# A change to a kernel

A Trainium2 kernel in raw Bass. Each change is traced through the code before it is run; then its result is given, and at the end why.

## The inputs

From the reference program:

~~~python
kernel_name = 'mk_gnn_preln_d1_gnn_r8_af5081'
_drawn_inputs = setup_inputs
def setup_inputs(seed: int=0):
    np.random.seed(seed)
    _w = jnp.asarray
    def _rec_inputs():
        import jax
        import jax.numpy as jnp
        _gk = jax.random.key(seed)
        x = -0.000202 + 1 * jax.random.normal(jax.random.fold_in(_gk, 1), (12500, 128), jnp.float32)
        src = jax.random.randint(jax.random.fold_in(_gk, 2), (200000,), 0, 12500, jnp.int32)
        dst = jax.random.randint(jax.random.fold_in(_gk, 3), (200000,), 0, 12500, jnp.int32)
        _o = jnp.argsort(dst, stable=True)
        src = src[_o]
        dst = dst[_o]
        return (x, src, dst)
    x, src, dst = _rec_inputs()
    def _L0_gnn_setup():
        import jax, jax.numpy as jnp
        import numpy as np
        N, E, F, H, L = (6250, 75000, 128, 128, 5)
        key = jax.random.key(seed)
        ks = jax.random.split(key, 16)
        s = 1.0 / np.sqrt(H)
        u = lambda k, shape: jax.random.uniform(k, shape, jnp.float32, -s, s)
        return {'x': jax.random.normal(ks[0], (N, F), jnp.float32), 'edge_index': jax.random.randint(ks[1], (2, E), 0, N, jnp.int64), 'enc_w1': u(ks[2], (H, F)), 'enc_b1': u(ks[3], (H,)), 'enc_w2': u(ks[4], (H, H)), 'enc_b2': u(ks[5], (H,)), 'conv_w': u(ks[6], (L, H, H)), 'gru_wih': u(ks[7], (3 * H, H)), 'gru_whh': u(ks[8], (3 * H, H)), 'gru_bih': u(ks[9], (3 * H,)), 'gru_bhh': u(ks[10], (3 * H,)), 'dec_w1': u(ks[11], (H, H)), 'dec_b1': u(ks[12], (H,)), 'dec_w2': u(ks[13], (F, H)), 'dec_b2': u(ks[14], (F,))}
    _L0_gnn_all = _L0_gnn_setup()
    _L0_gnn_in = {k: v for k, v in _L0_gnn_all.items() if k in ('enc_w1', 'enc_b1', 'enc_w2', 'enc_b2', 'conv_w', 'gru_wih', 'gru_whh', 'gru_bih', 'gru_bhh', 'dec_w1', 'dec_b1', 'dec_w2', 'dec_b2')}
    del _L0_gnn_all
    return {'x': x, 'src': src, 'dst': dst, 'L0_gnn_enc_w1': _L0_gnn_in['enc_w1'], 'L0_gnn_enc_b1': _L0_gnn_in['enc_b1'], 'L0_gnn_enc_w2': _L0_gnn_in['enc_w2'], 'L0_gnn_enc_b2': _L0_gnn_in['enc_b2'], 'L0_gnn_conv_w': _L0_gnn_in['conv_w'], 'L0_gnn_gru_wih': _L0_gnn_in['gru_wih'], 'L0_gnn_gru_whh': _L0_gnn_in['gru_whh'], 'L0_gnn_gru_bih': _L0_gnn_in['gru_bih'], 'L0_gnn_gru_bhh': _L0_gnn_in['gru_bhh'], 'L0_gnn_dec_w1': _L0_gnn_in['dec_w1'], 'L0_gnn_dec_b1': _L0_gnn_in['dec_b1'], 'L0_gnn_dec_w2': _L0_gnn_in['dec_w2'], 'L0_gnn_dec_b2': _L0_gnn_in['dec_b2']}
def setup_inputs(seed=0):
    import zlib
    import numpy as np
    out = dict(_drawn_inputs(seed))
    spreads = {}
    factors = {'L0_gnn_enc_w1': 3.444,
     'L0_gnn_enc_b1': 5.835,
     'L0_gnn_enc_w2': 3.867,
     'L0_gnn_enc_b2': 9.198,
     'L0_gnn_conv_w': 4.2,
     'L0_gnn_gru_wih': 2.715,
     'L0_gnn_gru_whh': 21.298,
     'L0_gnn_gru_bih': 200.0,
     'L0_gnn_gru_bhh': 200.0,
     'L0_gnn_dec_b1': 8.0,
     'L0_gnn_dec_b2': 4.985}
    for name, (base, spread) in spreads.items():
        noise = np.random.default_rng([zlib.crc32(name.encode()), seed]).standard_normal(out[name].shape)
        drawn = base * np.exp(spread * noise) if base else spread * noise
        out[name] = jnp.asarray(drawn.astype(out[name].dtype))
    for name, factor in factors.items():
        out[name] = (out[name] * factor).astype(out[name].dtype)
    return out
~~~

## The kernel

This version passes the check below. Parts that the changes do not touch are left out, as marked.

~~~python
from contextlib import ExitStack
import concourse.bass as bass
from concourse import mybir
P = 128
F32 = mybir.dt.float32
BF16 = mybir.dt.bfloat16
FP16 = mybir.dt.float16
FP8 = mybir.dt.float8e4
I32 = mybir.dt.int32
ALU = mybir.AluOpType
ACT = mybir.ActivationFunctionType
AX_X = mybir.AxisListType.X
N_NODES = 12500
N_EDGES = 200000
LAYERS = 5
H = 128
EPS = 1e-5
CHUNK = 512
J = CHUNK // P
CHUNKS = -(-N_NODES // CHUNK)
LAST = CHUNKS - 1
LAST_J = -(-(N_NODES - LAST * CHUNK) // P)
NODES_PAD = LAST * CHUNK + LAST_J * P
BLOCKS = NODES_PAD // P
TILES = -(-N_EDGES // P)
GT = 8
GROUPS = -(-TILES // GT)
GROUP_NODES = NODES_PAD // GROUPS
TILE_NODES = GROUP_NODES // GT
MARGIN = 64
TILE_WINDOW = TILE_NODES + 2 * MARGIN
WINDOW = GROUP_NODES + 2 * MARGIN
OLD = WINDOW - GROUP_NODES
STEPS = CHUNK // GROUP_NODES
ITER_TILES = STEPS * GT
TAIL_GROUPS = GROUPS - LAST * STEPS
SLOTS = 4
TILE_COLS = CHUNKS * ITER_TILES
AGG_COLS = (GROUPS - 1) * GROUP_NODES + WINDOW
QUARTER = 96
HALF = 2 * QUARTER
STRIP = 2 * HALF
STRIPS = LAST // 2
DENSE = STRIPS * STRIP
DENSE_CHUNKS = DENSE // CHUNK
BURST = DENSE_CHUNKS + STRIPS
SUB = 16
SUBS = HALF // SUB
Q_SUBS = QUARTER // SUB
SUB_TILES = 4
ALL_SUBS = LAST * SUBS
KEYS = BLOCKS * SUB
PIECES = 4
PARTS = STEPS
SPLITS = 3
COUNT_SCALE = 0.25
SQUARES_LIMIT = (16 * COUNT_SCALE) ** 2
PICK = SUB_TILES * 3
FIRST_COLS = -(-TILE_COLS // P)
def cuts(n, parts):
    return [(n * i + parts - 1) // parts for i in range(parts + 1)]
PIECE_AT = cuts(BLOCKS, PIECES)
PART_AT = cuts(BLOCKS, PARTS)
PART_BLOCKS = max(b - a for a, b in zip(PART_AT, PART_AT[1:]))
PIECE_BLOCKS = max(b - a for a, b in zip(PIECE_AT, PIECE_AT[1:]))
assert GROUP_NODES * GROUPS == NODES_PAD and GROUPS % SLOTS == 0 and STEPS == 2 * SLOTS and TAIL_GROUPS == SLOTS
assert MARGIN + NODES_PAD <= AGG_COLS and MARGIN <= GROUP_NODES and TILE_NODES * GT == GROUP_NODES
assert DENSE_CHUNKS * CHUNK == DENSE and KEYS < 2048 and PIECE_BLOCKS * SUB <= CHUNK and SUBS % 2 == 0
assert STEPS * (LAST - BURST) == LAST and SUB_TILES * P * COUNT_SCALE < 240
W_ENC1, W_ENC2, W_IH, W_HH, W_DEC1, W_DEC2, W_CONV = 0, 1, 2, 5, 8, 9, 10
W_BLOCKS = W_CONV + LAYERS
B_ENC1, B_ENC2, B_IH, B_HH, B_DEC1 = 0, 1, 2, 5, 8
B_COLS = 9
R, Z, N = 0, 1, 2
DUMP_ROWS = P
G_STEPS = 10
N_LOADS = 7
PREP_LIMITS, PREP_OUTSIDE, PREP_STATS, PREP_BUILD = 9, 14, 25, 38
KEY_STEPS = 5
def tiles_of(c, s):
    return min(GT, TILES - (c * STEPS + s) * GT) if isinstance(c, int) else GT
def wait(engine, semaphore, value):
    if not isinstance(value, int) or value > 0:
        engine.wait_ge(semaphore, value)
class Counts:
    def __init__(self, layer, dense):
        self.layer, self.dense = layer, dense
        self.v = layer * CHUNKS
        skip = DENSE_CHUNKS * STEPS - 1
        self.group = layer * GROUPS - (skip * layer if dense else 0)
        first = DENSE_CHUNKS - 1
# ... lines 92 to 97 left out
        before = total * self.layer - (skipped * self.layer if self.dense else 0)
# ... lines 99 to 101 left out
def gnn(nc, x, src, dst, dst_next, firsts, weights, biases, dec_b2, out):
    table = [nc.dram_tensor(f"table{i}", (NODES_PAD, H), F32, kind="Internal").ap() for i in range(2)]
    states = nc.dram_tensor("states", (CHUNKS, P, CHUNK), F32, kind="Internal").ap()
    adjacency = nc.dram_tensor("adjacency", (4 * STRIPS, P, BLOCKS * QUARTER // 2), BF16, kind="Internal").ap()
    sums = nc.dram_tensor("sums", (NODES_PAD + DUMP_ROWS, H), F32, kind="Internal").ap()
    def chunk_rows(rows, c, j):
        if j == J:
            return rows[0:LAST * CHUNK, :].rearrange("(c j p) f -> c p j f", p=P, j=J)[c, :, :, :]
        return rows[LAST * CHUNK:NODES_PAD, :].rearrange("(j p) f -> p j f", p=P)
    def by_tile(tile, j):
        return tile[:, 0:j * H].rearrange("p (j f) -> p j f", f=H)
    ctx = ExitStack()
    with ctx:
        def sb(name, shape, dt=F32):
            return ctx.enter_context(nc.sbuf_tensor(name, shape, dt))
        def ps(name):
            return ctx.enter_context(nc.psum_tensor(name, [P, CHUNK], F32))
        def sem(name):
            return ctx.enter_context(nc.semaphore(name))
        agg = sb("agg", [P, AGG_COLS])
# ... lines 122 to 142 left out
        h_old = [sb("h_old0", [P, CHUNK]), sb("h_old1", [P, CHUNK])]
        gate_r = sb("gate_r", [P, CHUNK])
        gate_z = sb("gate_z", [P, CHUNK])
        pre_n = sb("pre_n", [P, CHUNK])
        gate_n = sb("gate_n", [P, CHUNK])
        diff = sb("diff", [P, CHUNK])
        h_new = sb("h_new", [P, CHUNK])
        table_stage = sb("table_stage", [P, CHUNK])
        x_stage = sb("x_stage", [P, CHUNK])
        relu_h, decT, out_stage = gate_r, diff, table_stage
        m_in = [table_stage, x_stage]
        mean = sb("mean", [P, BLOCKS])
        rstd = sb("rstd", [P, BLOCKS])
# ... lines 156 to 215 left out
        r_ps, z_ps, hn_ps, in_ps = ps("r_ps"), ps("z_ps"), ps("hn_ps"), ps("in_ps")
# ... lines 217 to 245 left out
        agg_added = sem("agg_added")
        h_loaded = [sem("h_loaded0"), sem("h_loaded1")]
# ... lines 248 to 250 left out
        gru = sem("gru")
# ... lines 252 to 270 left out
        strip_out = sem("strip_out")
# ... lines 272 to 291 left out
        def wblock(k):
            return w[:, k * H:(k + 1) * H]
# ... lines 294 to 303 left out
                with engine.Else():
                    for layer in range(1, LAYERS):
                        dense(Counts(layer, True))
        def old_state(k, c, paired):
            if not paired:
                return 0, 16 * (k.v + c + 1)
            evens, odds = (CHUNKS + 1) // 2, CHUNKS // 2
            return (c % 2, 16 * ((CHUNKS + (k.layer - 1) * evens if c % 2 == 0 else (k.layer - 1) * odds) + c // 2 + 1))
        @block.sync
        def _(sp):
            sp.dma_start(x_rows[:, 0:NODES_PAD].rearrange("p (k f) -> p k f", f=H),
                         x.rearrange("(k p) f -> p k f", p=P)).then_inc(x_loaded, 16)
            def store_state(u, c, j, ready, count):
                sp.wait_ge(ready, count)
                sp.dma_start(states[c, :, 0:j * P], h_new[:, 0:j * P]).then_inc(state_stored, 16)
            def store_table(t, u, c, j):
                sp.wait_ge(table_out, u + 1)
                sp.dma_start(chunk_rows(table[t], c, j), by_tile(table_stage, j)).then_inc(table_stored, 16)
            def store_out(c, j):
                wait(sp, out_ready, c)
                sp.dma_start(by_tile(x_stage, j), chunk_rows(x, c, j)).then_inc(x_again, 16)
                sp.wait_ge(out_ready, c + 1)
                sp.dma_start(chunk_rows(out, c, j), by_tile(out_stage, j)).then_inc(out_stored, 16)
            def encoded(c, j):
                store_state(c, c, j, h0_ready, c + 1)
                store_table(0, c, c, j)
# ... lines 330 to 332 left out
            def load_old(v, c, j, buffer, used):
                wait(sp, gru, 5 * (v - used) + 3)
                sp.dma_start(h_old[buffer][:, 0:j * P], states[c, :, 0:j * P]).then_inc(h_loaded[buffer], 16)
            def finish(layer, v, c, j):
                if layer < LAYERS - 1:
                    store_state(v + CHUNKS, c, j, gru, 5 * v + 5)
                    store_table((layer + 1) % 2, v + CHUNKS, c, j)
                else:
                    store_out(c, j)
            def pick(c, u):
                for q in range(u * Q_SUBS, (u + 1) * Q_SUBS):
                    first = sp.value_load(start_i[0:1, bass.ds(c * SUBS + q, 1)], min_val=0, max_val=TILE_COLS - SUB_TILES)
                    sp.dma_start(picked[:, q * PICK:(q + 1) * PICK],
                                 edge_info[:, bass.ds(first * 3, PICK)]).then_inc(picked_loaded[u], 16)
            def store_quarter(c, u):
                sp.wait_ge(adj_out, (c * 2 + (u + 1)) * (Q_SUBS * PIECES))
# ... lines 349 to 382 left out
            def dense(k):
                def load_part(i, p):
                    wait(sp, part_used, (k.layer - 1) * STRIPS * PARTS + i * PARTS + (p - 1))
                    a, e = PART_AT[p], PART_AT[p + 1]
                    rows = adjacency.rearrange("(i h) p e -> i p h e", h=4)[i, :, :, a * QUARTER // 2:e * QUARTER // 2]
                    sp.dma_start(strip_part[:, p % 2, :, 0:(e - a) * QUARTER].bitcast(BF16), rows).then_inc(part_loaded[p % 2], 16)
# ... lines 389 to 396 left out
                    sp.wait_ge(adj_stored[u], 16 * LAST)
                load_part(0, 0)
                load_part(0, 1)
                rows = list(range(CHUNKS))
                each = -(-CHUNKS // (PARTS - 1))
                for p in range(2, PARTS + 1):
                    for c in rows[(p - 2) * each:(p - 1) * each]:
                        load_rows(c, J if c < LAST else LAST_J)
                    if p < PARTS:
                        load_part(0, p)
                with sp.Fori(1, STRIPS) as i:
                    for p in range(PARTS):
                        load_part(i, p)
                v = k.v
                load_old(v, 0, J, 0, 1)
                load_old(v + 1, 1, J, 1, 2)
                with sp.Fori(0, (LAST - 2) // 2) as i:
                    for odd in range(2):
                        c = i * 2 + odd
                        finish(k.layer, c + v, c, J)
                        load_old(c + (v + 2), c + 2, J, odd, 2)
                finish(k.layer, v + LAST - 2, LAST - 2, J)
                load_old(v + LAST, LAST, LAST_J, 0, 2)
                finish(k.layer, v + LAST - 1, LAST - 1, J)
                finish(k.layer, v + LAST, LAST, LAST_J)
            def general():
                def one_chunk(layer, c, j):
                    v = c + layer * CHUNKS
                    wait(sp, gru, 5 * (v - 1) + 3)
                    sp.sem_inc(turns[3], 1)
                    wait(sp, g_turned, v)
                    sp.dma_start(h_old[0][:, 0:j * P], states[c, :, 0:j * P]).then_inc(h_loaded[0], 16)
                    sp.dma_start(by_tile(sum_rows, j), chunk_rows(sums[0:NODES_PAD, :], c, j)).then_inc(g_rows, 16)
                    finish(layer, v, c, j)
                for layer in range(LAYERS):
                    sp.wait_ge(state_stored, 16 * CHUNKS * (layer + 1))
                    sp.wait_ge(g_zeros, layer + 1)
                    sp.dma_start(sums.rearrange("(p r) f -> p (r f)", p=P), agg[:, 0:NODES_PAD + DUMP_ROWS]).then_inc(g_cleared, 16)
                    sp.wait_ge(g_scattered, 16 * TILES * (layer + 1))
                    one_chunk(layer, 0, J)
                    with sp.Fori(1, LAST) as c:
                        one_chunk(layer, c, J)
                    one_chunk(layer, LAST, LAST_J)
# ... lines 440 to 494 left out
            def dense(k):
                pool.wait_ge(table_stored, 16 * CHUNKS * (k.layer + 1))
                gather_half(k, DENSE_CHUNKS - 1, 1, [STEPS - 1])
                with pool.Fori(DENSE_CHUNKS, LAST) as c:
                    both_halves(k, c)
                tail(k)
            def general():
                def one_tile(layer, t):
                    wait(pool, g_scattered, 16 * (layer * TILES + t))
                    pool.sem_inc(turns[0], 1)
                    nc.gpsimd.tensor_copy(tile_src[:, :], src_all[:, bass.ds(t, 1)]).then_inc(g_src, 1)
                    pool.wait_ge(g_src, layer * TILES + t + 1)
                    pool.sem_inc(turns[0], 1)
                    nc.gpsimd.indirect_dma_start(tile_messages, None, table[layer % 2],
                                                 bass.IndirectOffsetOnAxis(ap=tile_src[:, 0:1], axis=0)).then_inc(g_gathered, 16)
                    pool.wait_ge(g_step, G_STEPS * (layer * TILES + t + 1))
                    pool.sem_inc(turns[0], 1)
                    nc.gpsimd.indirect_dma_start(sums, bass.IndirectOffsetOnAxis(ap=tile_index[:, 0:1], axis=0),
                                                 tile_sums, None, compute_op=ALU.add).then_inc(g_scattered, 16)
                for layer in range(LAYERS):
                    pool.wait_ge(table_stored, 16 * CHUNKS * (layer + 1))
                    pool.wait_ge(g_cleared, 16 * (layer + 1))
                    one_tile(layer, 0)
                    with pool.Fori(1, TILES) as t:
                        one_tile(layer, t)
# ... lines 520 to 527 left out
        def _(act):
# ... lines 529 to 551 left out
            def gates(v, j):
                n = j * P
                act.wait_ge(gates_ps, 4 * v + 1)
                wait(act, gru, 5 * v)
                nc.scalar.activation(gate_r[:, 0:n], r_ps[:, 0:n], ACT.Sigmoid, bias=b_rz[:, R:R + 1]).then_inc(gates_rz, 1)
                act.wait_ge(gates_ps, 4 * v + 2)
                nc.scalar.activation(gate_z[:, 0:n], z_ps[:, 0:n], ACT.Sigmoid, bias=b_rz[:, Z:Z + 1]).then_inc(gates_rz, 1)
            def candidate(v, j):
                n = j * P
                act.wait_ge(gru, 5 * v + 2)
                nc.scalar.activation(gate_n[:, 0:n], pre_n[:, 0:n], ACT.Tanh, bias=b[:, B_IH + N:B_IH + N + 1]).then_inc(cand, 1)
            def make_table(v, c, j):
                n = j * P
                act.wait_ge(table_sum, v + (CHUNKS + 1))
                act.wait_ge(table_stored, 16 * (v + CHUNKS))
                nc.scalar.activation(table_stage[:, 0:n], table_ps[:, 0:n], ACT.Copy).then_inc(table_out, 1)
            def decode(v, c, j):
                n = j * P
                act.wait_ge(gru, 5 * v + 5)
                wait(act, dec1_done, c)
                nc.scalar.activation(relu_h[:, 0:n], h_new[:, 0:n], ACT.Relu).then_inc(relu_ready, 1)
                act.wait_ge(dec1_done, c + 1)
                wait(act, dec2_done, c)
                nc.scalar.activation(decT[:, 0:n], table_ps[:, 0:n], ACT.Relu, bias=b[:, B_DEC1:B_DEC1 + 1]).then_inc(decT_ready, 1)
                act.wait_ge(dec_biased, c + 1)
                nc.scalar.activation(out_stage[:, 0:n], out_stage[:, 0:n], ACT.Sigmoid).then_inc(dec_sig, 1)
            def chunk(layer, v, c, j):
                gates(v, j)
                candidate(v, j)
                (make_table if layer < LAYERS - 1 else decode)(v, c, j)
            def all_chunks(layer):
                v = layer * CHUNKS
                with act.Fori(0, LAST) as c:
                    chunk(layer, c + v, c, J)
                chunk(layer, v + LAST, LAST, LAST_J)
# ... lines 587 to 622 left out
            def dense(k):
                def split(n, c, odd, j):
                    rows = bass.ds(c * J, j)
                    act.wait_ge(m_loaded[odd], loads_of(k, c, odd))
                    wait(act, part_used, (k.layer - 1) * STRIPS * PARTS)
                    nc.scalar.activation(parts[:, rows, 0, :], by_tile(m_in[odd], j), ACT.Copy).then_inc(split_act, 1)
                    act.wait_ge(split_dve, 2 * n + 1)
                    nc.scalar.activation(parts[:, rows, 1, :], by_tile(diff, j), ACT.Copy).then_inc(split_act, 1)
                n = (k.layer - 1) * CHUNKS
                with act.Fori(0, LAST // 2) as i:
                    split(i * 2 + n, i * 2, 0, J)
                    split(i * 2 + (n + 1), i * 2 + 1, 1, J)
                split(n + LAST, LAST, 0, LAST_J)
                with act.Fori(0, STRIPS) as i:
                    act.wait_ge(part_used, (i + ((k.layer - 1) * STRIPS + 1)) * PARTS)
                    nc.scalar.activation(agg[:, bass.ds(i * STRIP + MARGIN, STRIP)], strip_ps[:, 0:STRIP], ACT.Copy,
                                         scale=1 / COUNT_SCALE).then_inc(strip_out, 1)
                all_chunks(k.layer)
            def general():
                for layer in range(LAYERS):
                    all_chunks(layer)
            choose(act, general, gathering, dense)
        @block.vector
        def _(dve):
# ... lines 647 to 749 left out
            def select_next(k, c, s, end):
                if s + 1 < STEPS:
                    if not (isinstance(c, int) and c == LAST and s + 1 >= end):
                        select(k, c, s + 1)
                else:
                    stage(k, c + 1)
                    select(k, c + 1, 0)
            def add(k, c, s, first=False):
                at = c * CHUNK + s * GROUP_NODES
                g = c * STEPS + (k.group + s)
                part = agg_ps[s % 2]
                dve.wait_ge(summed, g + 1)
                wait(dve, agg_added, 2 * g)
                cols = agg[:, bass.ds(at, OLD)]
                if first:
                    ops.tensor_copy(cols, part[:, 0:OLD]).then_inc(agg_added, 1)
                else:
                    ops.tensor_tensor(cols, cols, part[:, 0:OLD], ALU.add).then_inc(agg_added, 1)
                ops.tensor_copy(agg[:, bass.ds(at + OLD, GROUP_NODES)], part[:, OLD:WINDOW]).then_inc(agg_added, 1)
            def gru_step(layer, v, j, h, i_n):
                n = j * P
                dve.wait_ge(gates_rz, 2 * v + 1)
                dve.wait_ge(gates_ps, 4 * v + 3)
                wait(dve, cand, v)
                ops.scalar_tensor_tensor(out=pre_n[:, 0:n], in0=hn_ps[:, 0:n], scalar=b[:, B_HH + N:B_HH + N + 1],
                                         in1=gate_r[:, 0:n], op0=ALU.add, op1=ALU.mult).then_inc(gru, 1)
                dve.wait_ge(gru, 5 * v + 1)
                dve.wait_ge(gates_ps, 4 * v + 4)
                ops.tensor_tensor(pre_n[:, 0:n], pre_n[:, 0:n], i_n[:, 0:n], ALU.add).then_inc(gru, 1)
                dve.wait_ge(cand, v + 1)
                if layer == LAYERS - 1:
                    wait(dve, dec2_done, v - layer * CHUNKS)
                ops.tensor_tensor(diff[:, 0:n], h[:, 0:n], gate_n[:, 0:n], ALU.subtract).then_inc(gru, 1)
                dve.wait_ge(gru, 5 * v + 3)
                dve.wait_ge(gates_rz, 2 * v + 2)
                ops.tensor_tensor(diff[:, 0:n], diff[:, 0:n], gate_z[:, 0:n], ALU.mult).then_inc(gru, 1)
                dve.wait_ge(gru, 5 * v + 4)
                if layer < LAYERS - 1:
                    dve.wait_ge(table_sum, v + CHUNKS)
                    dve.wait_ge(state_stored, 16 * (v + CHUNKS))
                else:
                    dve.wait_ge(state_stored, 16 * CHUNKS * LAYERS)
                    dve.wait_ge(table_sum, CHUNKS * LAYERS)
                    wait(dve, relu_ready, v - layer * CHUNKS)
                ops.tensor_tensor(h_new[:, 0:n], diff[:, 0:n], gate_n[:, 0:n], ALU.add).then_inc(gru, 1)
            def decode(c, j):
                n = j * P
                dve.wait_ge(dec2_done, c + 1)
                wait(dve, out_stored, 16 * c)
                b2 = b2_all[:, :].rearrange("p (a f) -> p a f", a=1).broadcast_to([P, j, H])
                ops.tensor_tensor(by_tile(out_stage, j), by_tile(dec_ps, j), b2, ALU.add).then_inc(dec_biased, 1)
                dve.wait_ge(dec_sig, c + 1)
                dve.wait_ge(x_again, 16 * (c + 1))
                ops.tensor_tensor(out_stage[:, 0:n], out_stage[:, 0:n], x_stage[:, 0:n], ALU.add).then_inc(out_ready, 1)
# ... lines 804 to 872 left out
            def dense(k):
                layer = k.layer
                last_layer = layer == LAYERS - 1
                def split(c, j):
                    n = (layer - 1) * CHUNKS + c
                    rows = slice(c * J, c * J + j)
                    dve.wait_ge(split_act, 2 * n + 1)
                    wait(dve, split_dve, 2 * n)
                    ops.tensor_tensor(by_tile(diff, j), by_tile(m_in[c % 2], j), parts[:, rows, 0, :], ALU.subtract).then_inc(split_dve, 1)
                    dve.wait_ge(split_dve, 2 * n + 1)
                    dve.wait_ge(split_act, 2 * n + 2)
                    ops.tensor_tensor(parts[:, rows, 2, :], by_tile(diff, j), parts[:, rows, 1, :], ALU.subtract).then_inc(split_dve, 1)
# ... lines 885 to 892 left out
                        split(c, J if c < LAST else LAST_J)
                    select_next(k, c0, s, STEPS)
                    add(k, c0, s)
                with dve.Fori(c0 + 1, BURST) as c:
                    for s in range(STEPS):
                        select_next(k, c, s, STEPS)
                        add(k, c, s)
                def burst(c, start, end):
                    for s in range(STEPS):
                        select_next(k, c, s, STEPS)
                        if s < end:
                            gru_step(layer, start + s + k.v, J, h_old[s % 2], in_ps)
                        add(k, c, s)
                        if s < end and last_layer:
                            decode(start + s, J)
                if BURST < LAST - 1:
                    with dve.Fori(0, LAST - 1 - BURST) as i:
                        burst(i + BURST, i * STEPS, STEPS)
                burst(LAST - 1, LAST - STEPS, STEPS - 1)
                for s in range(TAIL_GROUPS):
                    select_next(k, LAST, s, TAIL_GROUPS)
                    add(k, LAST, s)
                    if s == 1:
                        gru_step(layer, k.v + LAST - 1, J, h_old[(LAST - 1) % 2], in_ps)
                    if s == 2 and last_layer:
                        decode(LAST - 1, J)
                gru_step(layer, k.v + LAST, LAST_J, h_old[LAST % 2], in_ps)
                if last_layer:
                    decode(LAST, LAST_J)
            def general():
# ... lines 923 to 964 left out
        def _(pe):
# ... lines 966 to 1009 left out
            def sum_group(k, c, s):
                g = c * STEPS + (k.group + s)
                slot = s % SLOTS
                n_tiles = tiles_of(c, s)
                pe.wait_ge(gathered[slot], k.gathered(c, s))
                pe.wait_ge(selected, g + 1)
                wait(pe, agg_added, 2 * (g - 1))
                for t in range(n_tiles):
                    at = t * TILE_NODES
                    last = mm(agg_ps[s % 2][:, at:at + TILE_WINDOW], messages[:, slot, t, :], selection[:, s % 2, t, :],
                              start=(t == 0), stop=(t == n_tiles - 1), skip_group_check=True)
                if n_tiles < GT:
                    at = n_tiles * TILE_NODES
                    last = mm(agg_ps[s % 2][:, at + MARGIN:WINDOW], messages[:, slot, 0, :], no_selection[:, at + MARGIN:WINDOW],
                              start=False, stop=True, skip_group_check=True)
                last.then_inc(summed, 1)
            def gates(v, c, j, complete, h, h_ready, in_bank):
                n = j * P
                a = agg[:, bass.ds(c * CHUNK + MARGIN, n)]
                pe.wait_ge(*complete)
                pe.wait_ge(*h_ready)
                wait(pe, gates_rz, 2 * v)
                wait(pe, cand, v)
                for gate, bank in ((R, r_ps), (Z, z_ps)):
                    mm(bank[:, 0:n], wblock(W_HH + gate), h[:, 0:n], start=True, stop=False)
                    mm(bank[:, 0:n], wblock(W_IH + gate), a, start=False, stop=True).then_inc(gates_ps, 1)
                mm(hn_ps[:, 0:n], wblock(W_HH + N), h[:, 0:n], start=True, stop=True).then_inc(gates_ps, 1)
                if in_bank is r_ps:
                    pe.wait_ge(gates_rz, 2 * v + 1)
                mm(in_bank[:, 0:n], wblock(W_IH + N), a, start=True, stop=True).then_inc(gates_ps, 1)
            def make_table(layer, v, c, j):
                pe.wait_ge(gru, 5 * v + 5)
                pe.wait_ge(table_out, v + CHUNKS)
                rows_of(table_ps, h_new, wblock(W_CONV + layer + 1), j).then_inc(table_sum, 1)
            def decode_first(c, j):
                n = j * P
                pe.wait_ge(relu_ready, c + 1)
                wait(pe, decT_ready, c)
                mm(table_ps[:, 0:n], wblock(W_DEC1), relu_h[:, 0:n], start=True, stop=True).then_inc(dec1_done, 1)
            def decode_second(c, j):
                pe.wait_ge(decT_ready, c + 1)
                wait(pe, dec_biased, c)
                rows_of(dec_ps, decT, wblock(W_DEC2), j).then_inc(dec2_done, 1)
            def finish(layer, v, c, j):
                if layer < LAYERS - 1:
                    make_table(layer, v, c, j)
                else:
                    decode_first(c, j)
                    decode_second(c, j)
# ... lines 1059 to 1076 left out
            def gathering(k, build):
# ... lines 1078 to 1105 left out
                if build:
                    pe.wait_ge(regular_sum, 2)
                    for i in range(3):
                        last = mm(agg_ps[0][0:1, 0:1], irregular[:, i:i + 1], ones_all[:, 0:1], start=(i == 0), stop=(i == 2))
                    last.then_inc(regular_sum, 1)
                finish(k.layer, v, LAST, LAST_J)
            def dense(k):
                layer = k.layer
                def sum_strip(i, p):
                    n = (layer - 1) * STRIPS * PARTS + i * PARTS + p
                    a, e = PART_AT[p], PART_AT[p + 1]
                    pe.wait_ge(part_loaded[p % 2], 16 * ((layer - 1) * STRIPS * PARTS // 2 + p // 2 + 1) + i * (16 * PARTS // 2))
                    pe.wait_ge(split_dve, 2 * ((layer - 1) * CHUNKS + -(-e // J)))
                    if p == 0:
                        wait(pe, strip_out, (layer - 1) * STRIPS + i)
                        pe.wait_ge(gru, 5 * k.v)
                    pe.sem_inc(turns[2], 1)
                    for block in range(a, e):
                        counts = strip_part[:, p % 2, :, (block - a) * QUARTER:(block - a + 1) * QUARTER]
                        for part in range(SPLITS):
                            last = mm(strip_ps[:, 0:STRIP].rearrange("f (h d) -> f h d", h=4), parts[:, block, part, :], counts,
                                      start=(block == 0 and part == 0), stop=(block == BLOCKS - 1 and part == SPLITS - 1))
                    last.then_inc(part_used, 1)
                def chunk_gates(c, j, odd, complete):
                    evens, odds = (CHUNKS + 1) // 2, CHUNKS // 2
                    before = (layer - 1) * odds if odd else CHUNKS + (layer - 1) * evens
                    ready = c * 8 + (16 * (before + 1) - 8 * odd)
                    gates(c + k.v, c, j, complete, h_old[odd], (h_loaded[odd], ready), in_ps)
                strips = (strip_out, layer * STRIPS)
                sum_group(k, DENSE_CHUNKS - 1, STEPS - 1)
                with pe.Fori(0, STRIPS) as i:
                    for s in range(STEPS):
                        sum_group(k, i + DENSE_CHUNKS, s)
                        sum_strip(i, s)
                chunk_gates(0, J, 0, strips)
                def burst(c, start, end):
                    for s in range(STEPS):
                        sum_group(k, c, s)
                        if s < end:
                            chunk_gates(start + s + 1, J, (s + 1) % 2, after(c))
                        if s <= end:
                            finish(layer, start + s + k.v, start + s, J)
                def after(c):
                    return (agg_added, 2 * (c * STEPS) + 2 * (k.group + 1))
                if BURST < LAST - 1:
                    with pe.Fori(0, LAST - 1 - BURST) as i:
                        burst(i + BURST, i * STEPS, STEPS)
                burst(LAST - 1, LAST - STEPS, STEPS - 2)
                for s in range(TAIL_GROUPS):
                    sum_group(k, LAST, s)
                    if s == 1:
                        chunk_gates(LAST - 1, J, (LAST - 1) % 2, after(LAST))
                    if s == 2:
                        finish(layer, k.v + LAST - 1, LAST - 1, J)
                chunk_gates(LAST, LAST_J, LAST % 2, (agg_added, 2 * (k.group + GROUPS)))
                finish(layer, k.v + LAST, LAST, LAST_J)
            def general():
                def one_tile(layer, t):
                    number = layer * TILES + t
                    pe.wait_ge(g_step, G_STEPS * number + 2)
                    mm(agg_ps[0][:, 0:P], ones_all[:, :], tile_diag, start=True, stop=True).then_inc(g_product, 1)
                    pe.wait_ge(g_step, G_STEPS * number + 3)
                    pe.wait_ge(g_gathered, 16 * (number + 1))
                    mm(agg_ps[1][:, 0:H], tile_equal, tile_messages, start=True, stop=True).then_inc(g_product, 1)
                def one_chunk(layer, c, j):
                    v = layer * CHUNKS + c
                    pe.wait_ge(g_rows, 16 * (v + 1))
                    wait(pe, g_agg, v)
                    for t in range(j):
                        last = nc.tensor.transpose(agg_ps[0][:, t * P:(t + 1) * P], sum_rows[:, t * H:(t + 1) * H], identity[:, :])
                    last.then_inc(g_turned, 1)
                    gates(v, c, j, (g_agg, v + 1), h_old[0], (h_loaded[0], 16 * (v + 1)), r_ps)
                    finish(layer, v, c, j)
                for layer in range(LAYERS):
                    one_tile(layer, 0)
                    with pe.Fori(1, TILES) as t:
                        one_tile(layer, t)
                    one_chunk(layer, 0, J)
                    with pe.Fori(1, LAST) as c:
                        one_chunk(layer, c, J)
                    one_chunk(layer, LAST, LAST_J)
            choose(pe, general, gathering, dense)
N_CONSTS = 12
def kernel(x, src, dst, L0_gnn_enc_w1, L0_gnn_enc_b1, L0_gnn_enc_w2, L0_gnn_enc_b2, L0_gnn_conv_w, L0_gnn_gru_wih,
# ... lines 1190 to 1218 left out
    aps = [nc.dram_tensor(f"in_{k}", a.shape, mybir.dt.from_np(a.dtype), kind="ExternalInput").ap() for k, a in arrays.items()]
    out = nc.dram_tensor("out", (NODES_PAD, H), F32, kind="ExternalOutput").ap()
# ... lines 1221 to 1224 left out
~~~

## The check

Each version is built for the chip and then run in the instruction-level simulator with its race detector on. The run must end, and the outputs must be finite and agree with the reference within bounds. A version can fail by a data race, a semaphore race, a deadlock, NaN or inf, wrong values, a read of memory that it has not written, or a refusal by the build. The simulator fills memory that was never written with NaN and refuses most reads of bytes that still belong to an earlier tile. The race detector takes semaphore waits and drains, with what follows from them, as order. Queue order serves between TensorE's matmuls and transposes, except in the row-tile case below; on another engine it does not order a compute instruction's write after an earlier compute instruction's read, whatever the distance. It also counts as data races, when nothing orders them, two engines on one PSUM bank and 32-partition quadrant, reads included; two matmuls from different row tiles of one tiling mode into one bank and quadrant; and two Pool instructions in which different Q7 cores both read or both write the same 16 partitions, the cores being counted from each operand's start partition. A wait on an engine's compute instruction covers its earlier compute instructions. Most reads of SBUF or PSUM bytes last written under another tensor's name are refused, padding included.

## Change 1, to the kernel above

~~~diff
--- before.py
+++ after.py
@@ -44,6 +44,11 @@
 DENSE = STRIPS * STRIP
 DENSE_CHUNKS = DENSE // CHUNK
 BURST = DENSE_CHUNKS + STRIPS
+EARLY = STRIP * (STRIPS - 1) // CHUNK
+LAG = STRIPS - EARLY
+BURST_GROUPS = (0, 1, 2, 4, 5, 6)
+BURSTS = LAST - 1 - BURST
+REST = LAST - 1 - EARLY - BURSTS * len(BURST_GROUPS)
 SUB = 16
 SUBS = HALF // SUB
 Q_SUBS = QUARTER // SUB
@@ -66,7 +71,8 @@
 assert GROUP_NODES * GROUPS == NODES_PAD and GROUPS % SLOTS == 0 and STEPS == 2 * SLOTS and TAIL_GROUPS == SLOTS
 assert MARGIN + NODES_PAD <= AGG_COLS and MARGIN <= GROUP_NODES and TILE_NODES * GT == GROUP_NODES
 assert DENSE_CHUNKS * CHUNK == DENSE and KEYS < 2048 and PIECE_BLOCKS * SUB <= CHUNK and SUBS % 2 == 0
-assert STEPS * (LAST - BURST) == LAST and SUB_TILES * P * COUNT_SCALE < 240
+assert EARLY % 2 == 0 and len(BURST_GROUPS) % 2 == 0 and 0 < REST < STEPS and LAG > 0 and LAST % 2 == 0
+assert SUB_TILES * P * COUNT_SCALE < 240
 W_ENC1, W_ENC2, W_IH, W_HH, W_DEC1, W_DEC2, W_CONV = 0, 1, 2, 5, 8, 9, 10
 W_BLOCKS = W_CONV + LAYERS
 B_ENC1, B_ENC2, B_IH, B_HH, B_DEC1 = 0, 1, 2, 5, 8
@@ -149,7 +155,7 @@
         h_new = sb("h_new", [P, CHUNK])
         table_stage = sb("table_stage", [P, CHUNK])
         x_stage = sb("x_stage", [P, CHUNK])
-        relu_h, decT, out_stage = gate_r, diff, table_stage
+        relu_h, decT, out_stage = gate_n, diff, table_stage
         m_in = [table_stage, x_stage]
         mean = sb("mean", [P, BLOCKS])
         rstd = sb("rstd", [P, BLOCKS])
@@ -304,11 +310,15 @@
                 with engine.Else():
                     for layer in range(1, LAYERS):
                         dense(Counts(layer, True))
-        def old_state(k, c, paired):
-            if not paired:
-                return 0, 16 * (k.v + c + 1)
-            evens, odds = (CHUNKS + 1) // 2, CHUNKS // 2
-            return (c % 2, 16 * ((CHUNKS + (k.layer - 1) * evens if c % 2 == 0 else (k.layer - 1) * odds) + c // 2 + 1))
+        def old_loads(k, c, buffer):
+            turns_of = (LAST - EARLY) // 2
+            if buffer == 0:
+                before = CHUNKS + (k.layer - 1) * (EARLY + turns_of + 1)
+                return c * 8 + (16 * (before + EARLY + 1) - 8 * EARLY)
+            return c * 8 + (16 * ((k.layer - 1) * turns_of + 1) - 8 * (EARLY + 1))
+        def early_loads(k, c):
+            before = CHUNKS + (k.layer - 1) * (EARLY + (LAST - EARLY) // 2 + 1)
+            return c * 16 + 16 * (before + 1)
         @block.sync
         def _(sp):
             sp.dma_start(x_rows[:, 0:NODES_PAD].rearrange("p (k f) -> p k f", f=H),
@@ -319,9 +329,10 @@
             def store_table(t, u, c, j):
                 sp.wait_ge(table_out, u + 1)
                 sp.dma_start(chunk_rows(table[t], c, j), by_tile(table_stage, j)).then_inc(table_stored, 16)
-            def store_out(c, j):
+            def load_x(c, j):
                 wait(sp, out_ready, c)
                 sp.dma_start(by_tile(x_stage, j), chunk_rows(x, c, j)).then_inc(x_again, 16)
+            def store_out(c, j):
                 sp.wait_ge(out_ready, c + 1)
                 sp.dma_start(chunk_rows(out, c, j), by_tile(out_stage, j)).then_inc(out_stored, 16)
             def encoded(c, j):
@@ -338,6 +349,7 @@
                     store_state(v + CHUNKS, c, j, gru, 5 * v + 5)
                     store_table((layer + 1) % 2, v + CHUNKS, c, j)
                 else:
+                    load_x(c, j)
                     store_out(c, j)
             def pick(c, u):
                 for q in range(u * Q_SUBS, (u + 1) * Q_SUBS):
@@ -397,26 +409,40 @@
                     sp.wait_ge(adj_stored[u], 16 * LAST)
                 load_part(0, 0)
                 load_part(0, 1)
-                rows = list(range(CHUNKS))
                 each = -(-CHUNKS // (PARTS - 1))
-                for p in range(2, PARTS + 1):
-                    for c in rows[(p - 2) * each:(p - 1) * each]:
+                for p in range(1, PARTS + 1):
+                    for c in range(0 if p == 1 else p * each - each, min(CHUNKS, p * each)):
                         load_rows(c, J if c < LAST else LAST_J)
-                    if p < PARTS:
+                    if 2 <= p < PARTS:
                         load_part(0, p)
-                with sp.Fori(1, STRIPS) as i:
+                v = k.v
+                last_layer = k.layer == LAYERS - 1
+                if LAG > 1:
+                    with sp.Fori(1, LAG) as i:
+                        for p in range(PARTS):
+                            load_part(i, p)
+                with sp.Fori(0, EARLY) as c:
+                    load_old(c + v, c, J, 0, 1)
                     for p in range(PARTS):
-                        load_part(i, p)
-                v = k.v
-                load_old(v, 0, J, 0, 1)
-                load_old(v + 1, 1, J, 1, 2)
-                with sp.Fori(0, (LAST - 2) // 2) as i:
+                        load_part(c + LAG, p)
+                        if p == 5:
+                            if last_layer:
+                                load_x(c, J)
+                            else:
+                                store_state(c + (v + CHUNKS), c, J, gru, (c + v) * 5 + 5)
+                    if last_layer:
+                        store_out(c, J)
+                    else:
+                        store_table((k.layer + 1) % 2, c + (v + CHUNKS), c, J)
+                load_old(v + EARLY, EARLY, J, 0, 1)
+                load_old(v + EARLY + 1, EARLY + 1, J, 1, 2)
+                with sp.Fori(0, (LAST - 2 - EARLY) // 2) as i:
                     for odd in range(2):
-                        c = i * 2 + odd
+                        c = i * 2 + (EARLY + odd)
+                        load_old(c + (v + 2), c + 2, J, odd, 2)
                         finish(k.layer, c + v, c, J)
-                        load_old(c + (v + 2), c + 2, J, odd, 2)
+                load_old(v + LAST, LAST, LAST_J, 0, 2)
                 finish(k.layer, v + LAST - 2, LAST - 2, J)
-                load_old(v + LAST, LAST, LAST_J, 0, 2)
                 finish(k.layer, v + LAST - 1, LAST - 1, J)
                 finish(k.layer, v + LAST, LAST, LAST_J)
             def general():
@@ -565,16 +591,24 @@
                 act.wait_ge(table_sum, v + (CHUNKS + 1))
                 act.wait_ge(table_stored, 16 * (v + CHUNKS))
                 nc.scalar.activation(table_stage[:, 0:n], table_ps[:, 0:n], ACT.Copy).then_inc(table_out, 1)
-            def decode(v, c, j):
+            def relu_state(v, c, j):
                 n = j * P
                 act.wait_ge(gru, 5 * v + 5)
                 wait(act, dec1_done, c)
                 nc.scalar.activation(relu_h[:, 0:n], h_new[:, 0:n], ACT.Relu).then_inc(relu_ready, 1)
+            def relu_first(c, j):
+                n = j * P
                 act.wait_ge(dec1_done, c + 1)
                 wait(act, dec2_done, c)
                 nc.scalar.activation(decT[:, 0:n], table_ps[:, 0:n], ACT.Relu, bias=b[:, B_DEC1:B_DEC1 + 1]).then_inc(decT_ready, 1)
+            def sigmoid_out(c, j):
+                n = j * P
                 act.wait_ge(dec_biased, c + 1)
                 nc.scalar.activation(out_stage[:, 0:n], out_stage[:, 0:n], ACT.Sigmoid).then_inc(dec_sig, 1)
+            def decode(v, c, j):
+                relu_state(v, c, j)
+                relu_first(c, j)
+                sigmoid_out(c, j)
             def chunk(layer, v, c, j):
                 gates(v, j)
                 candidate(v, j)
@@ -633,11 +667,36 @@
                     split(i * 2 + n, i * 2, 0, J)
                     split(i * 2 + (n + 1), i * 2 + 1, 1, J)
                 split(n + LAST, LAST, 0, LAST_J)
-                with act.Fori(0, STRIPS) as i:
+                def strip_sums(i):
                     act.wait_ge(part_used, (i + ((k.layer - 1) * STRIPS + 1)) * PARTS)
                     nc.scalar.activation(agg[:, bass.ds(i * STRIP + MARGIN, STRIP)], strip_ps[:, 0:STRIP], ACT.Copy,
                                          scale=1 / COUNT_SCALE).then_inc(strip_out, 1)
-                all_chunks(k.layer)
+                with act.Fori(0, LAG) as i:
+                    strip_sums(i)
+                with act.Fori(0, EARLY) as c:
+                    chunk(k.layer, c + k.v, c, J)
+                    strip_sums(c + LAG)
+                last_layer = k.layer == LAYERS - 1
+                def overlapped(v, c, j, next_j, first=False):
+                    candidate(v, j)
+                    if last_layer:
+                        relu_state(v, c, j)
+                        if not first:
+                            sigmoid_out(c - 1, J)
+                    if next_j:
+                        gates(v + 1, next_j)
+                    if last_layer:
+                        relu_first(c, j)
+                    else:
+                        make_table(v, c, j)
+                gates(k.v + EARLY, J)
+                overlapped(k.v + EARLY, EARLY, J, J, first=True)
+                with act.Fori(EARLY + 1, LAST - 1) as c:
+                    overlapped(c + k.v, c, J, J)
+                overlapped(k.v + LAST - 1, LAST - 1, J, LAST_J)
+                overlapped(k.v + LAST, LAST, LAST_J, 0)
+                if last_layer:
+                    sigmoid_out(LAST, LAST_J)
             def general():
                 for layer in range(LAYERS):
                     all_chunks(layer)
@@ -893,30 +952,44 @@
                         split(c, J if c < LAST else LAST_J)
                     select_next(k, c0, s, STEPS)
                     add(k, c0, s)
-                with dve.Fori(c0 + 1, BURST) as c:
+                if LAG > 1:
+                    with dve.Fori(c0 + 1, c0 + LAG) as c:
+                        for s in range(STEPS):
+                            select_next(k, c, s, STEPS)
+                            add(k, c, s)
+                with dve.Fori(0, EARLY) as early:
+                    c = early + (c0 + LAG)
                     for s in range(STEPS):
                         select_next(k, c, s, STEPS)
                         add(k, c, s)
-                def burst(c, start, end):
+                        if s == 2:
+                            gru_step(layer, early + k.v, J, h_old[0], r_ps)
+                        if s == 6 and last_layer:
+                            decode(early, J)
+                def late(c, j, buffer, first=False):
+                    gru_step(layer, c + k.v, j, h_old[buffer], in_ps)
+                    if last_layer and not first:
+                        decode(c - 1, J)
+                def burst(c, start, groups, first=False):
                     for s in range(STEPS):
                         select_next(k, c, s, STEPS)
-                        if s < end:
-                            gru_step(layer, start + s + k.v, J, h_old[s % 2], in_ps)
                         add(k, c, s)
-                        if s < end and last_layer:
-                            decode(start + s, J)
-                if BURST < LAST - 1:
-                    with dve.Fori(0, LAST - 1 - BURST) as i:
-                        burst(i + BURST, i * STEPS, STEPS)
-                burst(LAST - 1, LAST - STEPS, STEPS - 1)
+                        if s in groups:
+                            t = groups.index(s)
+                            late(start + t, J, t % 2, first=first and t == 0)
+                n = len(BURST_GROUPS)
+                if BURSTS > 0:
+                    burst(BURST, EARLY, BURST_GROUPS, first=True)
+                if BURSTS > 1:
+                    with dve.Fori(1, BURSTS) as i:
+                        burst(i + BURST, i * n + EARLY, BURST_GROUPS)
+                burst(LAST - 1, EARLY + BURSTS * n, tuple(range(REST)), first=BURSTS == 0)
                 for s in range(TAIL_GROUPS):
                     select_next(k, LAST, s, TAIL_GROUPS)
                     add(k, LAST, s)
                     if s == 1:
-                        gru_step(layer, k.v + LAST - 1, J, h_old[(LAST - 1) % 2], in_ps)
-                    if s == 2 and last_layer:
-                        decode(LAST - 1, J)
-                gru_step(layer, k.v + LAST, LAST_J, h_old[LAST % 2], in_ps)
+                        late(LAST - 1, J, 1)
+                late(LAST, LAST_J, 0)
                 if last_layer:
                     decode(LAST, LAST_J)
             def general():
@@ -1023,7 +1096,7 @@
                     last = mm(agg_ps[s % 2][:, at + MARGIN:WINDOW], messages[:, slot, 0, :], no_selection[:, at + MARGIN:WINDOW],
                               start=False, stop=True, skip_group_check=True)
                 last.then_inc(summed, 1)
-            def gates(v, c, j, complete, h, h_ready, in_bank):
+            def gates(v, c, j, complete, h, h_ready, in_bank, later=False):
                 n = j * P
                 a = agg[:, bass.ds(c * CHUNK + MARGIN, n)]
                 pe.wait_ge(*complete)
@@ -1034,6 +1107,11 @@
                     mm(bank[:, 0:n], wblock(W_HH + gate), h[:, 0:n], start=True, stop=False)
                     mm(bank[:, 0:n], wblock(W_IH + gate), a, start=False, stop=True).then_inc(gates_ps, 1)
                 mm(hn_ps[:, 0:n], wblock(W_HH + N), h[:, 0:n], start=True, stop=True).then_inc(gates_ps, 1)
+                if not later:
+                    gate_n_input(v, c, j, in_bank)
+            def gate_n_input(v, c, j, in_bank):
+                n = j * P
+                a = agg[:, bass.ds(c * CHUNK + MARGIN, n)]
                 if in_bank is r_ps:
                     pe.wait_ge(gates_rz, 2 * v + 1)
                 mm(in_bank[:, 0:n], wblock(W_IH + N), a, start=True, stop=True).then_inc(gates_ps, 1)
@@ -1111,6 +1189,7 @@
                 finish(k.layer, v, LAST, LAST_J)
             def dense(k):
                 layer = k.layer
+                last_layer = layer == LAYERS - 1
                 def sum_strip(i, p):
                     n = (layer - 1) * STRIPS * PARTS + i * PARTS + p
                     a, e = PART_AT[p], PART_AT[p + 1]
@@ -1126,39 +1205,70 @@
                             last = mm(strip_ps[:, 0:STRIP].rearrange("f (h d) -> f h d", h=4), parts[:, block, part, :], counts,
                                       start=(block == 0 and part == 0), stop=(block == BLOCKS - 1 and part == SPLITS - 1))
                     last.then_inc(part_used, 1)
-                def chunk_gates(c, j, odd, complete):
-                    evens, odds = (CHUNKS + 1) // 2, CHUNKS // 2
-                    before = (layer - 1) * odds if odd else CHUNKS + (layer - 1) * evens
-                    ready = c * 8 + (16 * (before + 1) - 8 * odd)
-                    gates(c + k.v, c, j, complete, h_old[odd], (h_loaded[odd], ready), in_ps)
-                strips = (strip_out, layer * STRIPS)
+                def chunk_gates(c, j, buffer, complete):
+                    gates(c + k.v, c, j, complete, h_old[buffer], (h_loaded[buffer], old_loads(k, c, buffer)), in_ps)
+                def after(c):
+                    return (agg_added, 2 * (c * STEPS) + 2 * (k.group + 1))
                 sum_group(k, DENSE_CHUNKS - 1, STEPS - 1)
-                with pe.Fori(0, STRIPS) as i:
+                with pe.Fori(0, LAG) as i:
                     for s in range(STEPS):
                         sum_group(k, i + DENSE_CHUNKS, s)
                         sum_strip(i, s)
-                chunk_gates(0, J, 0, strips)
-                def burst(c, start, end):
+                with pe.Fori(0, EARLY) as c:
+                    for s in range(STEPS):
+                        sum_group(k, c + (DENSE_CHUNKS + LAG), s)
+                        if s == 1:
+                            gates(c + k.v, c, J, (strip_out, c + ((layer - 1) * STRIPS + LAG)), h_old[0],
+                                  (h_loaded[0], early_loads(k, c)), r_ps, later=True)
+                        if s == 2:
+                            gate_n_input(c + k.v, c, J, r_ps)
+                        if s == 4:
+                            if last_layer:
+                                decode_first(c, J)
+                            else:
+                                make_table(layer, c + k.v, c, J)
+                        if s == 5 and last_layer:
+                            decode_second(c, J)
+                        sum_strip(c + LAG, s)
+                chunk_gates(EARLY, J, 0, (strip_out, layer * STRIPS))
+                def late(c, j, buffer, first=False, gates_of=None):
+                    if last_layer and not first:
+                        decode_second(c - 1, J)
+                    if gates_of is not None:
+                        chunk_gates(c + 1, J, 1 - buffer, after(gates_of))
+                    if last_layer:
+                        decode_first(c, j)
+                    else:
+                        make_table(layer, c + k.v, c, j)
+                def burst(c, start, groups, first=False, last=False):
                     for s in range(STEPS):
                         sum_group(k, c, s)
-                        if s < end:
-                            chunk_gates(start + s + 1, J, (s + 1) % 2, after(c))
-                        if s <= end:
-                            finish(layer, start + s + k.v, start + s, J)
-                def after(c):
-                    return (agg_added, 2 * (c * STEPS) + 2 * (k.group + 1))
-                if BURST < LAST - 1:
-                    with pe.Fori(0, LAST - 1 - BURST) as i:
-                        burst(i + BURST, i * STEPS, STEPS)
-                burst(LAST - 1, LAST - STEPS, STEPS - 2)
+                        if s in groups:
+                            t = groups.index(s)
+                            more = not (last and t == len(groups) - 1)
+                            late(start + t, J, t % 2, first=first and t == 0, gates_of=c if more else None)
+                n = len(BURST_GROUPS)
+                if BURSTS > 0:
+                    burst(BURST, EARLY, BURST_GROUPS, first=True)
+                if BURSTS > 1:
+                    with pe.Fori(1, BURSTS) as i:
+                        burst(i + BURST, i * n + EARLY, BURST_GROUPS)
+                burst(LAST - 1, EARLY + BURSTS * n, tuple(range(REST)), first=BURSTS == 0, last=True)
                 for s in range(TAIL_GROUPS):
                     sum_group(k, LAST, s)
                     if s == 1:
-                        chunk_gates(LAST - 1, J, (LAST - 1) % 2, after(LAST))
+                        chunk_gates(LAST - 1, J, 1, after(LAST))
+                        if last_layer:
+                            decode_second(LAST - 2, J)
                     if s == 2:
-                        finish(layer, k.v + LAST - 1, LAST - 1, J)
-                chunk_gates(LAST, LAST_J, LAST % 2, (agg_added, 2 * (k.group + GROUPS)))
-                finish(layer, k.v + LAST, LAST, LAST_J)
+                        if last_layer:
+                            decode_first(LAST - 1, J)
+                        else:
+                            make_table(layer, k.v + LAST - 1, LAST - 1, J)
+                chunk_gates(LAST, LAST_J, 0, (agg_added, 2 * (k.group + GROUPS)))
+                late(LAST, LAST_J, 0)
+                if last_layer:
+                    decode_second(LAST, LAST_J)
             def general():
                 def one_tile(layer, t):
                     number = layer * TILES + t
~~~

### Trace

**Step 1: hunks in order.**
- Constants: EARLY, LAG, BURST_GROUPS, BURSTS, REST and new asserts.
- `relu_h` moves from `gate_r` to `gate_n`.
- `old_state` is removed; `old_loads` and `early_loads` count `h_loaded`.
- SP: `load_x` is split from `store_out`; `load_rows` shifts earlier; there is an early loop with `load_old`, `load_part` and stores; in the late loop `load_old` precedes `finish`.
- ACT: `decode` is split in three; strip copies interleave with early chunks; `overlapped` puts the next gates before the table or decode.
- DVE: `gru_step` and `decode` in an early loop on `h_old[0]` and `r_ps`; `late` delays decode by one chunk.
- PE: the gate-N input matmul is split off; early loop; `late`; new bursts; new tail.

**Step 2: constants.** CHUNKS=25, LAST=24, LAST_J=2, NODES_PAD=12544, GROUPS=196, STEPS=8, STRIP=384, STRIPS=12, DENSE_CHUNKS=9, BURST=21. EARLY=4224//512=8, LAG=4, BURSTS=2, REST=24-1-8-12=3. Every new assert holds.

**Step 3: are strips and groups covered once on each engine?** PE runs strips 0..3, then `c + LAG` = 4..11, with groups of chunks 9..12, then 13..20. ACT copies 4+8 strips. SP loads strip 0, 1..3, then 4..11. DVE's `c0` is set in unprinted lines; the old loop `c0 + 1 .. BURST` with 12 strips fits c0=9. The new loops then give 10..12 and 13..20, followed by 21, 22, 23 and the tail. Counts agree.

**Step 4: does an early chunk read finished sums?** Chunk c reads columns 512c+64 up to 512c+576. The wait is strip_out ≥ (layer-1)*12+c+4, which covers up to 384(c+4)+64. At c=0: 1600 against 576. At c=4: 3136 against 2624. At c=7: 4288 against 4160. Enough. The copy of strip c+4 starts at 384(c+4)+64, above the read. Chunk 8 reads to 4672 and waits for all 12 strips, which end at 4672.

**Step 5: does DVE's add collide with ACT's copy of strip 11 (4288..4671)?** Adds (8,7) and (9,0) touch it. PE's `wait(pe, agg_added, 2 * (g - 1))` in much later groups precedes the `part_used` that ACT awaits, so they are ordered.

**Step 6: h_loaded counts.** Layer 0 gives 25 on buffer 0. Each dense layer adds 8 early plus chunks 8,10..24 (9), so 17; buffer 1 gets 9..23, so 8. `early_loads` gives 16(before+c+1). `old_loads` for c=8 gives 16(before+9), c=10 gives 16(before+10), c=24 gives 16(before+17). For buffer 1, c=9 in layer 1 gives 16, and c=23 gives 128. All match the SP sequence. Starts 8, 14 and 20 are even, so `t % 2` picks the proper buffer.

**Step 7: moved row loads.** each=4. p=1 gives rows 0..3, p=2 gives 4..7, ... p=7 gives 24, p=8 is empty: all 25. `load_part(0, 2)` waits for part 0, which needs splits through block 13, four chunks. Rows 4..7 come first on SP and need buffers freed by splits up to 5. If DVE splits four per step, as its partly unprinted loop suggests, it reaches them after add(9,0), which needs no strip. Part 1 is already issued. Later parts keep the same lead, so no cycle appears. The waits inside `load_rows` are left out.

**Step 8: early loop, trip c, any cycle?** SP: `load_old` (waits gru of c-1 at +3), parts 0..5, state store, parts 6, 7, table store. PE: gates at s=1 need that load and strip_out c+4, which ACT gives after chunk c-1. The gate-N input at s=2 waits `gates_rz` 2v+1. DVE adds group 2, then runs `gru_step`. PE at s=4 waits gru 5v+5 without owing DVE anything. SP waits on the same count only after issuing part 5, so PE's strips 4 and 5 are fed; parts 6 and 7 follow. Next trip, `load_old` comes after `table_out`, fed by PE's s=4. No cycle for c=0, 4 or 7. In layer 4, `decode_first` is at 4, `decode_second` at 5, DVE decode at 6; `store_out` waits after part 7 is issued. PE's next group 0 needs add 6, which precedes decode, and also the selection that DVE makes at s=7, after decode; decode's own waits are met by `decode_second` at 5, by ACT and by `load_x` after part 5.

**Step 9: is r_ps safe for three uses?** PE writes R, ACT reads it and increments gates_rz, PE waits, writes N, and DVE reads after gates_ps 4v+4. The next PE write waits cand v+1, hence gru 5v+2, after the DVE read. The bank of `strip_ps` is named in an unprinted line; the `gru` wait at p==0 and the old use of `in_ps` only after the strips fit its being `in_ps`, which the early loop avoids and chunk 8 takes after strip_out 12. The Trainium skill's PSUM page makes any two engines on one bank and quadrant a collision, so these waits are what matters.

**Step 10: staging buffers.** `load_x(0)` of layer 4 has no out_ready wait and overwrites `x_stage`, a split source. It is issued after parts of strip 4, whose part_used waits follow PE's wait on all splits. ACT's table_stage write follows its own wait on split_dve. `diff` was last read in a split; gru_step writes it after PE counts that depend on split_dve.

**Step 11: gate_n as relu_h.** DVE's last read of gate_n is gru 5v+5, awaited by `relu_state`. PE reads it in `decode_first`; ACT's next write is candidate(c+1), after `relu_first`, which waits dec1_done c+1. Gates(c+1) may overwrite gate_r meanwhile, since relu no longer lives there; it waits gru 5(v+1).

**Step 12: late pipeline.** DVE late(c) runs gru_step(c), then decode(c-1). In layer 4 gru 3 waits dec2_done c: PE's late(c) opens with `decode_second(c - 1)`, whose decT comes from ACT's previous overlapped. ACT then does relu_state(c), sigmoid_out(c-1), gates(c+1), relu_first(c). PE's gates(c+1) need cand(c), already issued; decode_first(c) follows. The wait dec_biased c-1 is met in late(c-1). SP's load(c+2) precedes store_out(c), whose out_ready needs gru_step(c+1); h(c+1) was loaded an iteration before. No cycle.

**Step 13: agg coverage late.** Burst 21 gates 9..14; burst 22 gates 15..20, and chunk 20 needs through group (21,0). Burst 23 gates 21 and 22; chunk 22 needs group (23,0), exactly `after(23)`, and its read ends at 11840, where add(23,1) begins. Chunk 23 uses `after(LAST)`; 24 waits for every add.

**Step 14: tail.** PE at s==1: gates 23, decode_second(22), which releases DVE's gru_step(23). At s==2: decode_first(23). Then gates 24, decode_second(23), decode_first(24), decode_second(24). ACT and DVE counts end at 25. SP runs seven trips over c=8..21, then load 24, finish 22, 23, 24.

**Step 15: DRAM and h_new.** Reading states[c] precedes its store through gru 5v+5. The h_new write waits state_stored and table_sum of the previous chunk, or relu_ready in layer 4. Next-layer tables go to the other table buffer, which Pool does not gather from.

**Step 16: removed name.** `old_state` has no printed user; gathering is partly left out, so this stays open.

**Step 17: weighing.** No fault was met. The riskiest new access is the early gate-N write into r_ps beside running strips, closed by `pe.wait_ge(gates_rz, 2 * v + 1)` and by cand v on the next write. Residual risk lies in unprinted aliases and DVE's split loop. The forecast is that the version passes.

Verdict before the run: it passes the check (chance of passing: 83 in 100).

### Result

The version passed the check.

## Why change 1 passed

A near version deadlocked:

~~~text
DeadlockException: Deadlock detected!
simulate(): machine quiescent with 5 timeline(s) still parked — deadlock:
  Core 0: ACT waits for PE, PE waits for ACT.
  The program has branches, so an instruction said to be still to come may never run.
  Core 0: ACT is stuck at I-9249 (RegisterAlu, just before kernel.py:582): gates_ps (Sem133) is 492 and must be >= 493. PE I-28865 (Matmult, kernel.py:1108) would add 1, but comes 8 instructions after I-28855, where PE is stuck; 7 more instructions would add to it.
[cut]
~~~

From that version to this one:

~~~diff
--- before.py
+++ after.py
@@ -1258,7 +1258,7 @@
                     sum_group(k, LAST, s)
                     if s == 1:
+                        chunk_gates(LAST - 1, J, 1, after(LAST))
                         if last_layer:
                             decode_second(LAST - 2, J)
-                        chunk_gates(LAST - 1, J, 1, after(LAST))
                     if s == 2:
                         if last_layer:
~~~

The easiest place to break is the new one-chunk lag in the last layer. In `overlapped`, ACT runs `gates(v + 1, next_j)` before `relu_first(c, j)`, so it asks for the next chunk's gate matmuls before it supplies decT for this one. PE must therefore issue those gates before `decode_second(c, J)`, which opens with `pe.wait_ge(decT_ready, c + 1)`.

The loops do this: `late` runs `decode_second(c - 1, J)`, then the gates of c+1. The tail writes the same order by hand, with `chunk_gates(LAST - 1, J, 1, after(LAST))` before `decode_second(LAST - 2, J)`.

The near version swaps these two. Chunk 23 of layer 4 has v = 4·25+23 = 123, and ACT's `gates_ps` wait is 4·123+1 = 493. The message has the semaphore at 492, all the gates through chunk 22. ACT is stuck there, inside `overlapped` for chunk 22, before its `relu_first`. The printed part does not name PE's semaphore; it is likely `decT_ready` at 23, which only that `relu_first` raises.

The rule comes from the code, and the message confirms it: each engine runs its own stream in order, so two crossed waits never end.

On a chip. No chip run of this version is shown, and a pass in the simulator leaves that open.

The trace in hindsight. The forecast was right. Steps 12 and 14 decided it: step 12 followed ACT's order through the lag, and step 14 noted "At s==1: gates 23, decode_second(22)", though it tied that place only to DVE's `gru_step(23)`, not to ACT's wait for gates 23 before `relu_first(22)`.

Step 7 is false in "through block 13": `PART_AT[1]` is (98+7)//8 = 13, an exclusive end, so the last block is 12; four chunks is right.

Step 9 guessed the bank of `strip_ps`, and step 7 rested on DVE's partly left-out split loop. Step 16 left `old_state` open. The pass shows that none of the three is a fault in the simulator, though it does not name the bank of `strip_ps` or show the left-out lines.

To carry over. When one engine's stage is moved to request the next item's inputs before delivering this item's result, check every hand-written tail on its partner engine for the same order, not only the loop body.
